# A change to a kernel

A Trainium2 kernel in raw Bass. Each change is traced through the code before it is run; then its result is given, and at the end why.

## The inputs

From the reference program:

~~~python
kernel_name = 'mk_seq_postln_d1_jaxref_r8_69b791'
~~~

The reference program's inputs, by name, type and shape:

~~~text
L0_attn_x: float32 [1, 1024, 256]
L0_attn_wq: float32 [256, 256]
L0_attn_wk: float32 [256, 64]
L0_attn_wv: float32 [256, 64]
L0_attn_wo: float32 [256, 256]
L0_ffn_router_weight: float32 [16, 256]
L0_ffn_router_bias: float32 [16]
L0_ffn_gate_up_proj: float32 [16, 256, 512]
L0_ffn_gate_up_proj_bias: float32 [16, 512]
L0_ffn_down_proj: float32 [16, 256, 256]
L0_ffn_down_proj_bias: float32 [16, 256]
~~~

## The kernel

This version passes the check below. Parts that the changes do not touch are left out, as marked.

~~~python
from contextlib import ExitStack
import numpy as np
import concourse.bass as bass
from concourse import mybir
ALU = mybir.AluOpType
ACT = mybir.ActivationFunctionType
AX = mybir.AxisListType
F32 = mybir.dt.float32
F32R = mybir.dt.float32r
BF16 = mybir.dt.bfloat16
I32 = mybir.dt.int32
U32 = mybir.dt.uint32
T, C = 1024, 256
HEADS, KV, DH = 32, 8, 8
WINDOW = 64
REP = HEADS // KV
P = 128
TILES = T // P
Q = 64
CC = C // P
FEAT = 32
GRP = 4
HALVES = KV // GRP
ROW_NEGMAX = 3 * DH
ROW_PAD = 3 * DH + 2
NEG = -1e30
E, D, TOPK = 16, 256, 4
# ... lines 28 to 32 left out
def wait_apart(eng, semaphore, value, settled, settled_value):
    eng.wait_ge(settled, settled_value)
    eng.wait_ge(semaphore, value)
def constants():
    inv = (1.0 / 10000.0 ** (np.arange(0, DH, 2, dtype=np.float32) / np.float32(DH))).astype(np.float32)
# ... lines 38 to 40 left out
    ident = np.eye(P, dtype=np.float32)
# ... lines 42 to 61 left out
def build(nc, a, out):
    with ExitStack() as ctx:
# ... lines 64 to 68 left out
        ident = sb("ident", [P, P])
# ... lines 70 to 82 left out
        logits = sb("logits", [P, TILES, E])
        router = sb("router", [P, CC, E])
        router_b = sb("router_b", [1, E])
        ones_row = sb("ones_row", [1, P])
# ... lines 87 to 109 left out
        q_t = [sb(f"q_t{p}", [P, 2, HALVES * REP, Q], F32R) for p in range(2)]
        q_max = [sb(f"q_max{p}", [P, 2, HALVES * REP, Q], F32R) for p in range(2)]
# ... lines 112 to 114 left out
        z_tile = [sb(f"z_tile{p}", [P, C]) for p in range(2)]
# ... lines 116 to 118 left out
        neg_max = sb("neg_max", [P, 8, GRP])
        max_rows = sb("max_rows", [P, 8, GRP, FEAT], F32R)
        probs = [sb(f"probs{i}", [P, 512]) for i in range(4)]
        o_tok = sb("o_tok", [P, 16, FEAT])
        o_inv = sb("o_inv", [P, 16])
        o_norm = sb("o_norm", [P, 16, DH])
        o_parts = sb("o_parts", [P, 16, FEAT], F32R)
        o_back = [sb(f"o_back{i}", [P, 16 * FEAT]) for i in range(2)]
        o_t = sb("o_t", [P, HALVES * REP, P], F32R)
# ... lines 128 to 134 left out
        zT_own = sb("zT_own", [P, CC, P])
        bank = [ctx.enter_context(nc.psum_tensor(f"bank{i}", [P, 512], F32)) for i in range(8)]
        b_mix, b_qt, b_o, b_s1, b_s2 = bank[0], bank[1:3], bank[3], bank[4:6], bank[6:8]
# ... lines 138 to 205 left out
        def ffn_tensor(pe):
# ... lines 207 to 235 left out
            def score_bias():
# ... lines 237 to 242 left out
                for b in (6, 7, 4, 5):
                    for tile in range(2):
                        t = 2 * ((b - 6) % 4) + tile
                        m = pe.matmul(bank[b][:, tile * C:(tile + 1) * C], scores_t[:, t * P:(t + 1) * P], down_b[:, :],
                                      start=True, stop=True)
                    m.then_inc(s["bias_done"], 1)
            def expert(e, i, k, first=False, last=False):
                unit(e, k, 0, 0)
                unit(e, k, 0, 1)
                if first:
# ... lines 253 to 258 left out
            pe.wait_ge(s["zT_lo_ready"], TILES)
            experts(pe, expert)
            down(E - 1, 1, 1)
        def ffn_scalar(act):
            def gelu(e, c, h, first):
                n = 4 * e + 2 * c + h
                act.wait_ge(s["gate_ready"], n + 1)
                if not (first and c == 0):
                    act.wait_ge(s["hid_ready"], n - 1)
                act.activation(glu[h][:, :], gate[h][:, :], ACT.Gelu_apprx_sigmoid).then_inc(s["glu_ready"], 1)
            def hi_of_hidden(e, c, h):
                n = 4 * e + 2 * c + h
                act.wait_ge(s["hid_ready"], n + 1)
                if not (isinstance(e, int) and e == 0):
                    act.wait_ge(s["y_done"], 4 * (e - 1) + 2 * c + 2)
                act.activation(hid_hi[c][:, h, :], hid[h][:, :], ACT.Copy).then_inc(s["hid_hi_ready"], 1)
            def split_up(e, i, k, early=False):
# ... lines 276 to 278 left out
                act.activation(w_up_hi[k][:, :, :], w_up[k][:, :, :], ACT.Copy).then_inc(s["w_up_hi_ready"], 1)
            def split_down(e, k, early=False):
                if not early:
                    act.wait_ge(s["y_done"], 4 * (e - 1))
                act.activation(w_dn_hi[k][:, :, :], w_dn[k][:, :, :], ACT.Copy).then_inc(s["w_dn_hi_ready"], 1)
            def expert(e, i, k, first=False, last=False):
                for c in range(2):
                    for h in range(2):
                        gelu(e, c, h, first)
                        hi_of_hidden(e, c, h)
                        if not last and (c, h) == (0, 0):
                            split_up(e + 1, i + k, 1 - k, first)
                        if not last and (c, h) == (0, 1):
                            split_down(e + 1, 1 - k, first)
# ... lines 293 to 297 left out
            for h in range(2):
                m = act.activation(scores_t[:, h * 512:(h + 1) * 512], bank[4 + h][0:E, :], ACT.Copy)
            m.then_inc(s["scores_t_ready"], 1)
            experts(act, expert)
        def ffn_vector(dve):
            def route_weights():
                dve.wait_ge(s["logits_ready"], TILES)
                for t in range(TILES):
                    dve.max(top_val[:, t, :], logits[:, t, :]).then_inc(s["top_done"], 1)
                dve.wait_ge(s["top_done"], TILES)
                for t in range(TILES):
                    dve.max_index(top_idx[:, t, :], top_val[:, t, :], logits[:, t, :]).then_inc(s["top_done"], 1)
                dve.tensor_tensor(top_rel[:, :, :], top_val[:, :, 0:TOPK],
                                  top_val[:, :, 0:1].broadcast_to([P, TILES, TOPK]), ALU.subtract).then_inc(s["top_rel_ready"], 1)
# ... lines 312 to 314 left out
                for r in range(TOPK):
                    m = dve.tensor_tensor(top_hot[:, :, r, :],
                                          expert_no.rearrange("p (o e) -> p o e", o=1).broadcast_to([P, TILES, E]),
                                          top_idx_f[:, :, r:r + 1].broadcast_to([P, TILES, E]), ALU.is_equal)
                m.then_inc(s["hot_ready"], 1)
                dve.wait_ge(s["top_exp_ready"], 1)
                dve.tensor_reduce(top_sum[:, :], top_exp[:, :, :], AX.X, ALU.add).then_inc(s["top_sum_ready"], 1)
# ... lines 322 to 324 left out
                dve.tensor_tensor(top_w[:, :, :], top_exp[:, :, :],
                                  top_inv[:, :].rearrange("p (t o) -> p t o", o=1).broadcast_to([P, TILES, TOPK]), ALU.mult
# ... lines 327 to 329 left out
                for r in range(TOPK):
                    m = dve.tensor_tensor(top_hot_w[:, :, r, :], top_hot[:, :, r, :],
                                          top_w[:, :, r:r + 1].broadcast_to([P, TILES, E]), ALU.mult)
                m.then_inc(s["hot_w_ready"], 1)
                dve.wait_ge(s["hot_w_ready"], 1)
                dve.tensor_reduce(scores_e[:, :, :], top_hot_w[:, :, :, :].rearrange("p t r e -> p t e r"), AX.X, ALU.add
                                  ).then_inc(s["scores_ready"], 1)
            def start_acc():
                dve.wait_ge(s["z_ready"], TILES)
                for i, b in enumerate((6, 7, 4, 5)):
                    dve.wait_ge(s["bias_done"], i + 1)
                    t = 2 * ((b - 6) % 4)
                    dve.tensor_tensor(acc[:, t:t + 2, :], bank[b][:, :].rearrange("p (t c) -> p t c", t=2), z_res[:, t:t + 2, :],
                                      ALU.add).then_inc(s["acc_ready"], 1)
                dve.wait_ge(s["acc_ready"], 4)
                dve.sem_inc(s["y_free"], 4)
            def gate_up(e, c, h, first):
                n = 4 * e + 2 * c + h
                dve.wait_ge(s["gu_done"], n + 1)
                if not (first and c == 0):
                    dve.wait_ge(s["glu_ready"], n - 1)
                dve.tensor_scalar(gate[h][:, :], bank[2 * h][:, :], up_b[:, bass.ds(e, 1), h:h + 1].rearrange("p o b -> p (o b)"),
                                  LIMIT, ALU.add, ALU.min).then_inc(s["gate_ready"], 1)
                dve.tensor_scalar(up[h][:, :], bank[2 * h + 1][:, :], up_b[:, bass.ds(e, 1), 2 + h:3 + h].rearrange("p o b -> p (o b)"),
                                  LIMIT, ALU.add, ALU.min).then_inc(s["gu_free"], 1)
                dve.wait_ge(s["gu_free"], n + 3)
                dve.tensor_scalar(up1[h][:, :], up[h][:, :], -LIMIT, 1.0, ALU.max, ALU.add).then_inc(s["up1_ready"], 1)
            def hidden(e, c, h, first=False):
# ... lines 358 to 360 left out
                if not (first and c == 0):
                    dve.wait_ge(s["hid_lo_ready"], n - 1)
                dve.tensor_tensor(hid[h][:, :], up1[h][:, :], glu[h][:, :], ALU.mult).then_inc(s["hid_ready"], 1)
            def accumulate(e, c):
                for pair in range(2):
# ... lines 366 to 368 left out
                    for tile in range(2):
                        t = 4 * c + 2 * pair + tile
                        i = dve.scalar_tensor_tensor(acc[:, t, :], bank[4 + 2 * c + pair][:, tile * C:(tile + 1) * C],
                                                     scores_e[:, t, bass.ds(e, 1)], acc[:, t, :], ALU.mult, ALU.add)
# ... lines 373 to 375 left out
            def expert(e, i, k, first=False, last=False):
                for c in range(2):
                    for h in range(2):
                        gate_up(e, c, h, first)
                        hidden(e, c, h, first)
                        if h == 0 and not first:
                            accumulate(e - 1, c)
                        if first and (c, h) == (0, 1):
# ... lines 384 to 391 left out
            def apply(c):
                dve.wait_ge(s["out_rstd_ready"], c + 1)
                for t in range(4 * c, 4 * c + 4):
                    dve.tensor_scalar(z_res[:, t, :], acc[:, t, :], out_mv[:, t, 0:1], out_rstd[:, t:t + 1],
                                      ALU.subtract, ALU.mult).then_inc(s["out_ready"], 1)
# ... lines 397 to 399 left out
            accumulate(E - 1, 0)
            finish(0)
            accumulate(E - 1, 1)
# ... lines 403 to 405 left out
        def ffn_gpsimd(pool):
            def lo_of_hidden(e, c, h):
                n = 4 * e + 2 * c + h
                pool.wait_ge(s["hid_hi_ready"], n + 1)
                pool.tensor_tensor(hid_lo[c][:, h, :], hid[h][:, :], hid_hi[c][:, h, :].bitcast(F32), ALU.subtract
                                   ).then_inc(s["hid_lo_ready"], 1)
            def split_up(e, k):
                pool.wait_ge(s["w_up_hi_ready"], e + 1)
                pool.tensor_tensor(w_up_lo[k][:, :, :], w_up[k][:, :, :], w_up_hi[k][:, :, :].bitcast(F32), ALU.subtract
                                   ).then_inc(s["w_up_ready"], 1)
            def split_down(e, k):
                pool.wait_ge(s["w_dn_hi_ready"], e + 1)
                pool.tensor_tensor(w_dn_lo[k][:, :, :], w_dn[k][:, :, :], w_dn_hi[k][:, :, :].bitcast(F32), ALU.subtract
                                   ).then_inc(s["w_ready"], 1)
            def expert(e, i, k, first=False, last=False):
# ... lines 421 to 427 left out
            def roots(c):
                t = slice(4 * c, 4 * c + 4)
                pool.wait_ge(s["out_mv_ready"], 4 * c + 4)
                pool.tensor_tensor(out_var[:, t], out_mv[:, t, 1], c_eps.broadcast_to([P, 4]), ALU.add
                                   ).then_inc(s["out_var_ready"], 1)
                pool.wait_ge(s["out_var_ready"], c + 1)
                pool.tensor_tensor(out_rstd[:, t], out_var[:, t], c_minus_half.broadcast_to([P, 4]), ALU.pow
                                   ).then_inc(s["out_rstd_ready"], 1)
            split_up(0, 0)
            split_down(0, 0)
            experts(pool, expert)
            roots(0)
            roots(1)
# ... lines 441 to 451 stand in the diff
                sp.dma_start(xT[p][:, :, :], a["x_t"].rearrange("(c p) (t n) -> p t c n", p=P, n=P)[:, t, :, :]
                             ).then_inc(s[f"xT_in{p}"], 16)
            load_tile(0, 0)
            sp.dma_start(w_qkv[:, :, :], a["w_qkv"].rearrange("(c p) n -> p c n", p=P)).then_inc(s["qkv_w_in"], 16)
# ... lines 456 to 459 left out
            sp.dma_start(ident[:, :], a["c_ident"]).then_inc(s["consts_in"], 16)
# ... lines 461 to 463 left out
            sp.dma_start(router[:, :, :], a["router_t"].rearrange("(c p) e -> p c e", p=P)).then_inc(s["router_in"], 16)
            sp.dma_start(router_b[:, :], a["router_b"]).then_inc(s["router_in"], 16)
            with sp.Fori(1, TILES // 2) as i:
# ... lines 467 to 470 left out
        @block.tensor
        def _(pe):
            def qkv(t, p):
                pe.wait_ge(s["xT_ready"], t + 1)
                n = 0
                for c in range(CC):
                    for x, w in ((xT_hi, w_qkv_hi), (xT_lo, w_qkv_hi), (xT_hi, w_qkv_lo)):
                        m = pe.matmul(b_mix[:, 0:QKV], x[p][:, c, :], w[:, c, :], start=n == 0, stop=n == 3 * CC - 1)
                        n += 1
                m.then_inc(s["qkv_done"], 1)
            def transpose_qk(t, p):
                pe.wait_ge(s["qk_lo_ready"], t + 1)
                pe.wait_ge(s["qk_dup_ready"], t + 1)
                for h in range(HALVES):
                    for j in range(REP):
                        f = (h * REP + j) * GRP
                        m = pe.transpose(b_qt[h][:, j * P:(j + 1) * P], qk_parts[p][:, f:f + GRP, :].bitcast(F32), ident[:, :])
                    m.then_inc(s["q_transposed"], 1)
                pe.wait_ge(s["v_psum_read"], t + 1)
                for h in range(HALVES):
                    f = HEADS + h * GRP
# ... lines 492 to 498 stand in the diff
                    pe.wait_ge(s["k_lead_ready"], t + 1)
                if not (early and n < 2):
                    pe.wait_ge(s["max_done"], 8 * t + n - 1)
                b = b_s1[n % 2]
                pe.matmul(b[:, :], ident_b[:, :], mask[:, 0, :], start=True, stop=False)
                j = h * REP + 2 * pp
# ... lines 505 to 522 stand in the diff
                pe.matmul(b[:, :], ident_b[:, :], mask[:, 1, :], start=True, stop=False)
                for g in range(2):
                    m = pe.matmul(b[:, g * 256:(g + 1) * 256], k_t[p][:, h * GRP + 2 * gp + g, qt * Q:qt * Q + P],
# ... lines 526 to 541 stand in the diff
                pe.wait_ge(s["o_t_ready"], 2 * t + 2)
                for j in range(HALVES * REP):
                    m = pe.matmul(b_mix[:, 0:C], o_t[:, j, :], w_o3[:, j, :], start=j == 0, stop=j == HALVES * REP - 1)
                m.then_inc(s["attn_done"], 1)
# ... lines 546 to 558 stand in the diff
                qkv(0, 0)
                pe.wait_ge(s["const_ready"], 1)
# ... lines 561 to 612 stand in the diff
        def _(act):
            def v_copies(t, p, early):
                act.wait_ge(s["rope_terms"], t + 1)
                if not early:
                    act.wait_ge(s["pv_done"], 8 * (t - 1))
                v = b_mix[:, C + KV * DH:QKV].rearrange("p (k d) -> p k d", d=DH)
                act.activation(v_own[p][:, :, 0:DH], v, ACT.Copy)
                act.activation(v_lead[p][Q:P, :, 0:DH], v[0:Q], ACT.Copy).then_inc(s["v_psum_read"], 1)
            def q_copies(t, p):
                for h in range(HALVES):
                    act.wait_ge(s["q_transposed"], 2 * t + h + 1)
                    act.activation(q_t[p][:, :, h * REP:(h + 1) * REP, :],
                                   b_qt[h][:, :].rearrange("p (j s q) -> p s j q", j=REP, s=2), ACT.Copy
                                   ).then_inc(s["q_t_ready"], 1)
            def exponentials(t, n, early):
                act.wait_ge(s["s2_done"], 8 * t + n + 1)
                if not (early and n < 4):
# ... lines 630 to 654 stand in the diff
                if not first:
                    act.wait_ge(s["v_psum_read"], t + 1)
                act.activation(v_lead[p][0:Q, :, 0:DH], (v_own[1 - p] if not first else v_zero)[Q:P, :, 0:DH], ACT.Copy
                               ).then_inc(s["v_ready"], 1)
            v_zero = v_own[1]
            def head():
# ... lines 661 to 704 stand in the diff
                    dve.wait_ge(s["k_transposed"], t - 1)
                parts = qk_parts[p]
                dve.tensor_copy(parts[:, :, 0:DH], roped[:, :, :]).then_inc(s["qk_hi_ready"], 1)
                dve.wait_ge(s["qk_hi_ready"], t + 1)
                dve.tensor_tensor(parts[:, 0:HEADS, 2 * DH:3 * DH], roped[:, 0:HEADS, :],
                                  parts[:, 0:HEADS, 0:DH].bitcast(F32), ALU.subtract)
                dve.tensor_tensor(parts[:, HEADS:QK_HEADS, DH:2 * DH], roped[:, HEADS:QK_HEADS, :],
                                  parts[:, HEADS:QK_HEADS, 0:DH].bitcast(F32), ALU.subtract).then_inc(s["qk_lo_ready"], 1)
            def k_copies(t, p, early):
                dve.wait_ge(s["k_transposed"], t + 1)
                if not early:
                    dve.wait_ge(s["s2_done"], 8 * (t - 1))
                    dve.wait_ge(s["k_lead_ready"], t)
                for h in range(HALVES):
                    m = dve.tensor_tensor(
                        k_t[p][:, h * GRP:(h + 1) * GRP, WINDOW:WINDOW + P],
                        b_mix[:, h * P:(h + 1) * P].rearrange("p (o n) -> p o n", o=1).broadcast_to([P, GRP, P]),
                        group_of.rearrange("p (g o) -> p g o", o=1).broadcast_to([P, GRP, P]), ALU.mult)
                m.then_inc(s["k_t_ready"], 1)
            def row_max(t, n):
# ... lines 725 to 770 stand in the diff
                if not first:
                    dve.wait_ge(s["z_ready"], t)
                dve.tensor_tensor(resid[:, :], b_mix[:, 0:C], x_res[:, bass.ds(t, 1), :].rearrange("p o c -> p (o c)"), ALU.add
                                  ).then_inc(s["resid_ready"], 1)
                dve.wait_ge(s["resid_ready"], t + 1)
                dve.bn_stats(stats[:, :], resid[:, :]).then_inc(s["stats_ready"], 1)
                wait_apart(dve, s["stats_ready"], t + 1, s["x_in"], 16)
                dve.bn_aggr(mean_var[:, :], stats[:, :]).then_inc(s["mean_var_ready"], 1)
            def setup():
# ... lines 780 to 782 left out
                dve.tensor_tensor(w_qkv_lo[:, :, :], w_qkv[:, :, :], w_qkv_hi[:, :, :].bitcast(F32), ALU.subtract
                                  ).then_inc(s["w_qkv_ready"], 1)
                dve.wait_ge(s["consts_in"], 80)
                dve.tensor_copy(ident_b[:, :], ident[:, :])
                dve.tensor_copy(mask[:, :, :], mask_f[:, :, :]).then_inc(s["const_ready"], 1)
                dve.wait_ge(s["presets"], 1)
            def setup_late():
                dve.wait_ge(s["o_w_in"], 16)
                dve.tensor_copy(w_o_hi[:, :, :], w_o[:, :, :]).then_inc(s["w_o_hi_ready"], 1)
                dve.wait_ge(s["w_o_hi_ready"], 1)
                dve.scalar_tensor_tensor(w_o3[:, :, :], w_o_hi[:, :, :].bitcast(F32), lo_row, w_o[:, :, :],
                                         ALU.mult, ALU.add).then_inc(s["w_o_ready"], 1)
# ... lines 795 to 825 stand in the diff
            def copy(to, from_, shape):
                return pool.tensor_tensor(to, from_, c_one.rearrange("p (a b) -> p a b", a=1).broadcast_to(shape), ALU.mult)
            def split_x(t, half_t, p, early):
                if not early:
                    pool.wait_ge(s["qkv_done"], t - 1)
                pool.wait_ge(s[f"xT_in{p}"], 16 * half_t + 16)
                copy(xT_hi[p][:, :, :], xT[p][:, :, :], [P, CC, P]).then_inc(s["xT_hi_ready"], 1)
                pool.wait_ge(s["xT_hi_ready"], t + 1)
                pool.tensor_tensor(xT_lo[p][:, :, :], xT[p][:, :, :], xT_hi[p][:, :, :].bitcast(F32), ALU.subtract
                                   ).then_inc(s["xT_ready"], 1)
            def duplicate_hi(t, p, early):
# ... lines 837 to 841 left out
                copy(parts[:, HEADS:QK_HEADS, 2 * DH:3 * DH], roped[:, HEADS:QK_HEADS, :], [P, KV, DH]
                     ).then_inc(s["qk_dup_ready"], 1)
            def carry_keys(t, p, early):
                if not early:
                    pool.wait_ge(s["s2_done"], 8 * (t - 1))
                pool.wait_ge(s["k_t_ready"], t)
                copy(k_t[p][:, :, 0:WINDOW], k_t[1 - p][:, :, P:P + WINDOW].bitcast(F32), [P, KV, WINDOW]
                     ).then_inc(s["k_lead_ready"], 1)
            def root(t):
                n = ROOT_STEPS * t
                def step(k, out_, x, y, op):
# ... lines 853 to 864 stand in the diff
                                   ALU.subtract).then_inc(s["zT_lo_ready"], 1)
            def head():
                pool.memset(ones_row[:, :], 1.0)
                for c, value in ((c_eps, EPS), (c_minus_half, -0.5), (c_minus_one, -1.0), (c_one, 1.0)):
                    pool.memset(c, value)
                for v in (*v_lead, *v_own):
                    pool.memset(v[:, :, :], 0.0)
                pool.memset(o_parts[:, :, :].bitcast(F32), 0.0)
# ... lines 873 to 878 stand in the diff
                pool.wait_ge(s["consts_in"], 80)
                for parts in qk_parts:
                    m = pool.tensor_copy(parts[:, :, 3 * DH:FEAT], qk_const[:, :, :])
                m.then_inc(s["qk_const_ready"], 1)
                pool.tensor_copy(k_t[0][:, :, 0:WINDOW],
# ... lines 884 to 899 stand in the diff
           "c_rope", "c_ident", "c_mask", "c_small", "c_qk")
def kernel(L0_attn_x, L0_attn_wq, L0_attn_wk, L0_attn_wv, L0_attn_wo, L0_ffn_router_weight, L0_ffn_router_bias,
           L0_ffn_gate_up_proj, L0_ffn_gate_up_proj_bias, L0_ffn_down_proj, L0_ffn_down_proj_bias):
# ... lines 903 to 905 left out
    wq = np.asarray(L0_attn_wq).reshape(C, HALVES, GRP, REP, DH).transpose(0, 1, 3, 2, 4).reshape(C, C)
    wo = np.asarray(L0_attn_wo).reshape(HALVES, GRP, REP, DH, C).transpose(0, 2, 1, 3, 4)
    wo3 = np.zeros((HALVES, REP, GRP, FEAT, C), wo.dtype)
    for r in range(3):
        wo3[:, :, :, r * DH:(r + 1) * DH] = wo
    gu = np.asarray(L0_ffn_gate_up_proj).reshape(E, C, D, 2).transpose(0, 1, 3, 2).reshape(E, C, 2 * D)
    gub = np.asarray(L0_ffn_gate_up_proj_bias).reshape(E, CC, P, 2).transpose(2, 0, 3, 1).reshape(P, E, 4)
    arrays = {
        "x": x, "x_t": x.T, "w_qkv": np.concatenate([wq, np.asarray(L0_attn_wk), np.asarray(L0_attn_wv)], 1),
        "w_o": wo3.reshape(HALVES * REP * P, C), "router_t": np.asarray(L0_ffn_router_weight).T,
        "router_b": np.asarray(L0_ffn_router_bias)[None, :], "w_up": gu, "w_dn": np.asarray(L0_ffn_down_proj),
# ... lines 917 to 921 left out
    out = nc.dram_tensor("out", (1, T, C), F32, kind="ExternalOutput").ap()
# ... lines 923 to 925 left out
~~~

## The check

Each version is built for the chip and then run in the instruction-level simulator with its race detector on. The run must end, and the outputs must be finite and agree with the reference within bounds. A version can fail by a data race, a semaphore race, a deadlock, NaN or inf, wrong values, a read of memory that it has not written, or a refusal by the build. The simulator fills memory that was never written with NaN and refuses most reads of bytes that still belong to an earlier tile.

## Change 1, to the kernel above

~~~diff
--- before.py
+++ after.py
@@ -441,11 +441,13 @@
         block = ctx.enter_context(nc.Block())
         def iterations(eng, head, iteration):
             head()
-            iteration(0, 0, 0, has_route=False)
-            with eng.Fori(0, TILES // 2 - 1) as i:
+            iteration(0, 0, 0, first=True, early=True)
+            iteration(1, 0, 1, early=True)
+            with eng.Fori(1, TILES // 2 - 1) as i:
+                iteration(2 * i, i, 0)
                 iteration(2 * i + 1, i, 1)
-                iteration(2 * i + 2, i + 1, 0)
-            iteration(TILES - 1, TILES // 2 - 1, 1, has_front=False)
+            iteration(TILES - 2, TILES // 2 - 1, 0, ahead=False)
+            iteration(TILES - 1, TILES // 2 - 1, 1, front=False, ahead=False)
         @block.sync
         def _(sp):
             def load_tile(t, p):
@@ -492,7 +494,7 @@
                     m = pe.transpose(b_mix[:, h * P:(h + 1) * P], qk_parts[p][:, f:f + GRP, :].bitcast(F32), ident[:, :])
                 m.then_inc(s["k_transposed"], 1)
             def scores_for_max(t, p, n, early):
-                qt, h, pp = n // 4, n // 2 % 2, n % 2
+                h, qt, pp = n // 4, n // 2 % 2, n % 2
                 if n == 0:
                     pe.wait_ge(s["q_t_ready"], 2 * t + 2)
                     pe.wait_ge(s["k_t_ready"], t + 1)
@@ -505,18 +507,16 @@
                 pe.matmul(b[:, :], q_t[p][:, qt, j:j + 2, :].rearrange("p j q -> p (j q)"),
                           k_t[p][:, h * GRP:(h + 1) * GRP, qt * Q:qt * Q + P], start=False, stop=True
                           ).then_inc(s["s1_done"], 1)
-            def transpose_max(t):
-                pe.wait_ge(s["max_rows_ready"], t + 1)
-                for h in range(HALVES):
-                    for qt in range(2):
-                        for pp in range(2):
-                            m = pe.transpose(b_qt[h][:, (2 * qt + pp) * P:(2 * qt + pp + 1) * P],
-                                             max_rows[:, qt * 4 + h * 2 + pp, :, :].bitcast(F32), ident[:, :])
-                    m.then_inc(s["max_transposed"], 1)
+            def transpose_max(t, h):
+                pe.wait_ge(s["max_rows_ready"], 2 * t + h + 1)
+                for block in range(4):
+                    m = pe.transpose(b_qt[h][:, block * P:(block + 1) * P], max_rows[:, 4 * h + block, :, :].bitcast(F32),
+                                     ident[:, :])
+                m.then_inc(s["max_transposed"], 1)
             def scores(t, p, n, early):
-                qt, h, gp = n // 4, n // 2 % 2, n % 2
-                if n == 0:
-                    pe.wait_ge(s["q_max_ready"], 2 * t + 2)
+                h, qt, gp = n // 4, n // 2 % 2, n % 2
+                if n % 4 == 0:
+                    pe.wait_ge(s["q_max_ready"], 2 * t + h + 1)
                 if not (early and n < 2):
                     pe.wait_ge(s["exp_done"], 8 * t + n - 1)
                 b = b_s2[n % 2]
@@ -526,16 +526,16 @@
                                   q_max[p][:, qt, h * REP:(h + 1) * REP, :], start=False, stop=g == 1)
                 m.then_inc(s["s2_done"], 1)
             def values(t, p, n, early):
-                qt, h, gp = n // 4, n // 2 % 2, n % 2
+                h, qt, gp = n // 4, n // 2 % 2, n % 2
                 if n == 0:
                     pe.wait_ge(s["v_ready"], t + 1)
                 if n % 4 == 0 and not (early and n == 0):
-                    pe.wait_ge(s["o_tok_ready"], 2 * t + qt)
+                    pe.wait_ge(s["o_tok_ready"], 2 * t + h)
                 pe.wait_ge(s["exp_done"], 8 * t + n + 1)
                 v = (v_lead, v_own)[qt][p]
                 for g in range(2):
                     r = (2 * gp + g) * FEAT
-                    m = pe.matmul(b_o[r:r + FEAT, h * 256:(h + 1) * 256], v[:, h * GRP + 2 * gp + g, :],
+                    m = pe.matmul(b_o[r:r + FEAT, qt * 256:(qt + 1) * 256], v[:, h * GRP + 2 * gp + g, :],
                                   probs[n % 4][:, g * 256:(g + 1) * 256], start=True, stop=True)
                 m.then_inc(s["pv_done"], 1)
             def out_proj(t):
@@ -546,13 +546,13 @@
             def transpose_z(t, p):
                 pe.wait_ge(s["z_ready"], t + 1)
                 for c in range(CC):
-                    m = pe.transpose(b_mix[:, c * P:(c + 1) * P], z_tile[p][:, c * P:(c + 1) * P], ident[:, :])
+                    m = pe.transpose(b_qt[1][:, c * P:(c + 1) * P], z_tile[p][:, c * P:(c + 1) * P], ident[:, :])
                 m.then_inc(s["z_transposed"], 1)
             def route(t):
                 pe.wait_ge(s["zT_hi_ready"], t + 1)
                 for c in range(CC):
-                    pe.matmul(b_mix[:, 0:E], zT_own[:, c, :], router[:, c, :], start=c == 0, stop=False)
-                pe.matmul(b_mix[:, 0:E], ones_row[:, :], router_b[:, :], start=False, stop=True
+                    pe.matmul(b_qt[1][:, 0:E], zT_own[:, c, :], router[:, c, :], start=c == 0, stop=False)
+                pe.matmul(b_qt[1][:, 0:E], ones_row[:, :], router_b[:, :], start=False, stop=True
                           ).then_inc(s["logits_done"], 1)
             def head():
                 pe.wait_ge(s["w_qkv_ready"], 1)
@@ -561,52 +561,63 @@
                 transpose_qk(0, 0)
                 for n in range(8):
                     scores_for_max(0, 0, n, True)
-                transpose_max(0)
+                    if n == 4:
+                        transpose_max(0, 0)
+                pe.wait_ge(s["k_t_ready"], 1)
+                qkv(1, 1)
+                transpose_max(0, 1)
                 pe.wait_ge(s["w_o_ready"], 1)
                 pe.wait_ge(s["router_in"], 32)
-            def iteration(t, half_t, p, has_route=True, has_front=True):
-                early = not has_route
-                if has_front:
-                    if has_route:
-                        pe.wait_ge(s["resid_ready"], t)
-                    else:
-                        pe.wait_ge(s["k_t_ready"], 1)
-                    qkv(t + 1, 1 - p)
-                scores(t, p, 0, early)
-                scores(t, p, 1, early)
+            def iteration(t, half_t, p, first=False, early=False, front=True, ahead=True):
+                scores(t, p, 0, first)
+                scores(t, p, 1, first)
                 for n in range(3):
-                    values(t, p, n, early)
-                    scores(t, p, n + 2, early)
-                if has_front:
+                    values(t, p, n, first)
+                    scores(t, p, n + 2, first)
+                if front:
                     transpose_qk(t + 1, 1 - p)
                 for n in range(3, 8):
-                    values(t, p, n, early)
+                    values(t, p, n, first)
                     if n + 2 < 8:
-                        scores(t, p, n + 2, early)
-                    if has_front:
-                        scores_for_max(t + 1, 1 - p, n - 3, False)
-                if has_route:
-                    if has_front:
-                        pe.wait_ge(s["k_t_ready"], t + 2)
-                    transpose_z(t - 1, 1 - p)
-                if has_front:
-                    for n in range(5, 8):
-                        scores_for_max(t + 1, 1 - p, n, False)
-                        if n == 5 and has_route:
-                            route(t - 1)
-                elif has_route:
-                    route(t - 1)
-                if has_route:
-                    pe.wait_ge(s["logits_ready"], t)
-                else:
-                    pe.wait_ge(s["k_t_ready"], 2)
-                out_proj(t)
-                if has_front:
-                    transpose_max(t + 1)
+                        scores(t, p, n + 2, first)
+                    if n == 6 and not first:
+                        if front:
+                            pe.wait_ge(s["k_t_ready"], t + 2)
+                        else:
+                            pe.wait_ge(s["resid_ready"], t - 1)
+                        out_proj(t - 1)
+                    if n > 3 and front:
+                        scores_for_max(t + 1, 1 - p, n - 4, False)
+                if not early:
+                    transpose_z(t - 2, p)
+                if front:
+                    scores_for_max(t + 1, 1 - p, 4, False)
+                    transpose_max(t + 1, 0)
+                    scores_for_max(t + 1, 1 - p, 5, False)
+                if not early:
+                    route(t - 2)
+                if ahead:
+                    if first:
+                        pe.wait_ge(s["k_t_ready"], 2)
+                    else:
+                        pe.wait_ge(s["resid_ready"], t)
+                    qkv(t + 2, p)
+                if front:
+                    scores_for_max(t + 1, 1 - p, 6, False)
+                    scores_for_max(t + 1, 1 - p, 7, False)
+                    if not early:
+                        pe.wait_ge(s["logits_ready"], t - 1)
+                    transpose_max(t + 1, 1)
             iterations(pe, head, iteration)
-            pe.wait_ge(s["resid_ready"], TILES)
+            pe.wait_ge(s["logits_ready"], TILES - 2)
+            transpose_z(TILES - 2, 0)
+            pe.wait_ge(s["resid_ready"], TILES - 1)
+            out_proj(TILES - 1)
+            route(TILES - 2)
+            pe.wait_ge(s["logits_ready"], TILES - 1)
             transpose_z(TILES - 1, 1)
             route(TILES - 1)
+            pe.wait_ge(s["resid_ready"], TILES)
             pe.wait_ge(s["logits_ready"], TILES)
             ffn_tensor(pe)
         @block.scalar
@@ -630,25 +641,28 @@
                     act.wait_ge(s["pv_done"], 8 * t + n - 3)
                 act.activation(probs[n % 4][:, :], b_s2[n % 2][:, :], ACT.Exp, scale=float(DH) ** -0.5
                                ).then_inc(s["exp_done"], 1)
-            def normalised(t, p, early):
+            def normalised(t, p):
                 act.wait_ge(s["rstd_step"], ROOT_STEPS * t + ROOT_STEPS)
                 act.activation(z_tile[p][:, :], resid[:, :], ACT.Identity, bias=shift[:, :], scale=rstd[:, :])
                 act.activation(z_res[:, bass.ds(t, 1), :].rearrange("p o c -> p (o c)"), resid[:, :], ACT.Identity,
                                bias=shift[:, :], scale=rstd[:, :]).then_inc(s["z_ready"], 1)
-            def o_copy(t, qt, early):
-                act.wait_ge(s["o_back_ready"], 2 * t + qt + 1)
-                if not early and qt == 0:
+            def o_copy(t, h, early):
+                act.wait_ge(s["o_back_ready"], 2 * t + h + 1)
+                if not early and h == 0:
                     act.wait_ge(s["attn_done"], t)
-                act.activation(o_t[:, :, qt * Q:(qt + 1) * Q], o_back[qt][:, :].rearrange("p (j q) -> p j q", q=Q), ACT.Copy
+                act.activation(o_t[:, h * REP:(h + 1) * REP, :].rearrange("p j (s q) -> p j s q", s=2),
+                               o_back[h][:, :].rearrange("p (s j q) -> p j s q", s=2, j=REP), ACT.Copy
                                ).then_inc(s["o_t_ready"], 1)
-            def z_copies(t):
+            def z_copies(t, tail=False):
                 act.wait_ge(s["z_transposed"], t + 1)
-                zp = b_mix[:, 0:C].rearrange("p (c n) -> p c n", c=CC)
+                if tail:
+                    act.wait_ge(s["zT_lo_ready"], t)
+                zp = b_qt[1][:, 0:C].rearrange("p (c n) -> p c n", c=CC)
                 act.activation(zT_own[:, :, :], zp, ACT.Copy).then_inc(s["zT_own_ready"], 1)
                 act.activation(zT_hi[:, :, bass.ts(t, P)], zp, ACT.Copy).then_inc(s["zT_hi_ready"], 1)
             def logits_copy(t):
                 act.wait_ge(s["logits_done"], t + 1)
-                act.activation(logits[:, bass.ds(t, 1), :], b_mix[:, 0:E].rearrange("p (o e) -> p o e", o=1), ACT.Copy
+                act.activation(logits[:, bass.ds(t, 1), :], b_qt[1][:, 0:E].rearrange("p (o e) -> p o e", o=1), ACT.Copy
                                ).then_inc(s["logits_ready"], 1)
             def front_v(t, p, first, early):
                 v_copies(t, p, early)
@@ -661,44 +675,50 @@
                 act.wait_ge(s["presets_v"], 1)
                 front_v(0, 0, True, True)
                 q_copies(0, 0)
-            def iteration(t, half_t, p, has_route=True, has_front=True):
-                early = not has_route
-                exponentials(t, 0, early)
-                exponentials(t, 1, early)
-                if has_front:
-                    front_v(t + 1, 1 - p, False, early)
+            def iteration(t, half_t, p, first=False, early=False, front=True, ahead=True):
+                exponentials(t, 0, first)
+                exponentials(t, 1, first)
+                if front:
+                    front_v(t + 1, 1 - p, False, first)
                 for n in range(2, 5):
-                    exponentials(t, n, early)
-                if has_front:
+                    exponentials(t, n, first)
+                if front:
                     q_copies(t + 1, 1 - p)
-                for n in range(5, 8):
-                    exponentials(t, n, early)
-                o_copy(t, 0, early)
-                o_copy(t, 1, early)
-                if has_route:
-                    z_copies(t - 1)
-                    logits_copy(t - 1)
-                normalised(t, p, early)
+                exponentials(t, 5, first)
+                exponentials(t, 6, first)
+                exponentials(t, 7, first)
+                o_copy(t, 0, first)
+                if not early:
+                    z_copies(t - 2)
+                if not first:
+                    normalised(t - 1, 1 - p)
+                if not early:
+                    logits_copy(t - 2)
+                o_copy(t, 1, first)
             iterations(act, head, iteration)
-            z_copies(TILES - 1)
+            z_copies(TILES - 2, tail=True)
+            logits_copy(TILES - 2)
+            normalised(TILES - 1, 1)
+            z_copies(TILES - 1, tail=True)
             logits_copy(TILES - 1)
             ffn_scalar(act)
         @block.vector
         def _(dve):
-            def rope_qk(t, p, early):
+            def rope_terms(t):
                 dve.wait_ge(s["qkv_done"], t + 1)
                 qk = b_mix[:, 0:QK_HEADS * DH].rearrange("p (h d) -> p h d", d=DH)
                 hd = DH // 2
                 tab = rope[:, bass.ds(t, 1), :]
                 def table(lo, n):
                     return tab[:, :, lo:lo + n].broadcast_to([P, QK_HEADS, n])
-                if not early:
-                    dve.wait_ge(s["qk_dup_ready"], t)
                 dve.tensor_tensor(rope_a[:, :, :], qk, table(0, DH), ALU.mult)
                 dve.tensor_tensor(rope_b[:, :, 0:hd], qk[:, :, hd:DH], table(DH, hd), ALU.mult)
                 dve.tensor_tensor(rope_b[:, :, hd:DH], qk[:, :, 0:hd], table(DH + hd, hd), ALU.mult
                                   ).then_inc(s["rope_terms"], 1)
+            def rope_qk(t, p, early):
                 dve.wait_ge(s["rope_terms"], t + 1)
+                if not (isinstance(t, int) and t == 0):
+                    dve.wait_ge(s["qk_dup_ready"], t)
                 dve.tensor_tensor(roped[:, :, :], rope_a[:, :, :], rope_b[:, :, :], ALU.add).then_inc(s["rope_sum"], 1)
                 dve.wait_ge(s["rope_sum"], t + 1)
                 if not early:
@@ -725,46 +745,38 @@
                 dve.wait_ge(s["s1_done"], 8 * t + n + 1)
                 dve.tensor_reduce(neg_max[:, n, :], b_s1[n % 2][:, :].rearrange("p (g k) -> p g k", g=GRP),
                                   AX.X, ALU.max, negate=True).then_inc(s["max_done"], 1)
-            def max_parts(t, first):
-                dve.wait_ge(s["max_done"], 8 * t + 8)
+            def max_parts(t, h, first):
+                dve.wait_ge(s["max_done"], 8 * t + 4 * h + 4)
                 if not first:
-                    dve.wait_ge(s["max_transposed"], 2 * t)
-                dve.tensor_copy(max_rows[:, :, :, ROW_NEGMAX:ROW_NEGMAX + 1], neg_max[:, :, :].rearrange("p n (g o) -> p n g o", o=1)
-                                ).then_inc(s["max_hi_ready"], 1)
-                dve.wait_ge(s["max_hi_ready"], t + 1)
-                dve.tensor_tensor(max_rows[:, :, :, ROW_NEGMAX + 1:ROW_NEGMAX + 2],
-                                  neg_max[:, :, :].rearrange("p n (g o) -> p n g o", o=1),
-                                  max_rows[:, :, :, ROW_NEGMAX:ROW_NEGMAX + 1].bitcast(F32), ALU.subtract
+                    dve.wait_ge(s["max_transposed"], 2 * t + h - 1)
+                rows, value = max_rows[:, 4 * h:4 * h + 4], neg_max[:, 4 * h:4 * h + 4, :].rearrange("p n (g o) -> p n g o", o=1)
+                dve.tensor_copy(rows[:, :, :, ROW_NEGMAX:ROW_NEGMAX + 1], value).then_inc(s["max_hi_ready"], 1)
+                dve.wait_ge(s["max_hi_ready"], 2 * t + h + 1)
+                dve.tensor_tensor(rows[:, :, :, ROW_NEGMAX + 1:ROW_NEGMAX + 2], value,
+                                  rows[:, :, :, ROW_NEGMAX:ROW_NEGMAX + 1].bitcast(F32), ALU.subtract
                                   ).then_inc(s["max_rows_ready"], 1)
-            def add_max(t, p, early):
-                for h in range(HALVES):
-                    dve.wait_ge(s["max_transposed"], 2 * t + h + 1)
-                    if not early and h == 0:
-                        dve.wait_ge(s["s2_done"], 8 * (t - 1))
-                    dve.tensor_tensor(q_max[p][:, :, h * REP:(h + 1) * REP, :],
-                                      b_qt[h][:, :].rearrange("p (s j q) -> p s j q", s=2, j=REP),
-                                      q_t[p][:, :, h * REP:(h + 1) * REP, :].bitcast(F32), ALU.add
-                                      ).then_inc(s["q_max_ready"], 1)
-            def normalise(t, qt, first):
-                n = 2 * t + qt
-                dve.wait_ge(s["pv_done"], 8 * t + 4 * qt + 4)
+            def add_max(t, p, h, early):
+                dve.wait_ge(s["max_transposed"], 2 * t + h + 1)
+                if not early and h == 0:
+                    dve.wait_ge(s["s2_done"], 8 * (t - 1))
+                dve.tensor_tensor(q_max[p][:, :, h * REP:(h + 1) * REP, :],
+                                  b_qt[h][:, :].rearrange("p (s j q) -> p s j q", s=2, j=REP),
+                                  q_t[p][:, :, h * REP:(h + 1) * REP, :].bitcast(F32), ALU.add
+                                  ).then_inc(s["q_max_ready"], 1)
+            def take_values(t, h, first):
+                n = 2 * t + h
+                dve.wait_ge(s["pv_done"], 8 * t + 4 * h + 4)
+                if not (first and h == 0):
+                    dve.wait_ge(s["o_norm_ready"], n)
                 dve.transpose(o_tok[:, :, :].rearrange("p b f -> p (b f)"), b_o[:, :]).then_inc(s["o_tok_ready"], 1)
                 dve.wait_ge(s["o_tok_ready"], n + 1)
                 dve.reciprocal(o_inv[:, :], o_tok[:, :, DH]).then_inc(s["o_inv_ready"], 1)
-                dve.wait_ge(s["o_inv_ready"], n + 1)
-                dve.tensor_tensor(o_norm[:, :, :], o_tok[:, :, 0:DH],
-                                  o_inv[:, :].rearrange("p (b o) -> p b o", o=1).broadcast_to([P, 16, DH]), ALU.mult
-                                  ).then_inc(s["o_norm_ready"], 1)
-                dve.wait_ge(s["o_norm_ready"], n + 1)
-                dve.tensor_copy(o_parts[:, :, 0:DH], o_norm[:, :, :]).then_inc(s["o_hi_ready"], 1)
-                dve.tensor_copy(o_parts[:, :, 2 * DH:3 * DH], o_norm[:, :, :])
-                dve.wait_ge(s["o_hi_ready"], n + 1)
-                dve.tensor_tensor(o_parts[:, :, DH:2 * DH], o_norm[:, :, :], o_parts[:, :, 0:DH].bitcast(F32), ALU.subtract
-                                  ).then_inc(s["o_parts_ready"], 1)
+            def give_back(t, h, first):
+                n = 2 * t + h
                 dve.wait_ge(s["o_parts_ready"], n + 1)
                 if not first:
                     dve.wait_ge(s["o_t_ready"], n - 1)
-                dve.transpose(o_back[qt][:, :], o_parts[:, :, :].rearrange("p b f -> p (b f)").bitcast(F32)
+                dve.transpose(o_back[h][:, :], o_parts[:, :, :].rearrange("p b f -> p (b f)").bitcast(F32)
                               ).then_inc(s["o_back_ready"], 1)
             def residual(t, first):
                 dve.wait_ge(s["attn_done"], t + 1)
@@ -795,31 +807,51 @@
                 dve.wait_ge(s["x_in"], 16)
             def head():
                 setup()
+                rope_terms(0)
                 rope_qk(0, 0, True)
                 setup_late()
                 k_copies(0, 0, True)
                 for n in range(8):
                     row_max(0, n)
-                max_parts(0, True)
-                add_max(0, 0, True)
-            def iteration(t, half_t, p, has_route=True, has_front=True):
-                first = not has_route
-                if has_front:
+                    if n == 3:
+                        max_parts(0, 0, True)
+                    if n == 5:
+                        add_max(0, 0, 0, True)
+                max_parts(0, 1, True)
+                rope_terms(1)
+                add_max(0, 0, 1, True)
+            def iteration(t, half_t, p, first=False, early=False, front=True, ahead=True):
+                if front:
                     rope_qk(t + 1, 1 - p, first)
+                take_values(t, 0, first)
+                if front:
                     k_copies(t + 1, 1 - p, first)
-                normalise(t, 0, first)
-                if has_front:
-                    for n in range(8):
-                        row_max(t + 1, n)
-                        if n == 4:
-                            normalise(t, 1, first)
-                    max_parts(t + 1, False)
-                else:
-                    normalise(t, 1, first)
-                residual(t, first)
-                if has_front:
-                    add_max(t + 1, 1 - p, first)
+                    row_max(t + 1, 0)
+                    row_max(t + 1, 1)
+                give_back(t, 0, first)
+                if front:
+                    row_max(t + 1, 2)
+                if not first:
+                    residual(t - 1, early)
+                if front:
+                    row_max(t + 1, 3)
+                    max_parts(t + 1, 0, False)
+                take_values(t, 1, first)
+                if front:
+                    row_max(t + 1, 4)
+                    add_max(t + 1, 1 - p, 0, first)
+                    row_max(t + 1, 5)
+                give_back(t, 1, first)
+                if front:
+                    row_max(t + 1, 6)
+                    row_max(t + 1, 7)
+                    max_parts(t + 1, 1, False)
+                if ahead:
+                    rope_terms(t + 2)
+                if front:
+                    add_max(t + 1, 1 - p, 1, first)
             iterations(dve, head, iteration)
+            residual(TILES - 1, False)
             ffn_vector(dve)
         @block.gpsimd
         def _(pool):
@@ -853,12 +885,22 @@
                     pool.tensor_tensor(out_, x, y, op).then_inc(s["rstd_step"], 1)
                     pool.wait_ge(s["rstd_step"], n + k)
                 pool.wait_ge(s["mean_var_ready"], t + 1)
-                if not (isinstance(t, int) and t == 0):
-                    pool.wait_ge(s["z_ready"], t)
                 step(1, var_eps[:, :], mean_var[:, 1:2], c_eps, ALU.add)
                 step(2, rstd[:, :], var_eps[:, :], c_minus_half, ALU.pow)
                 step(3, mean_rstd[:, :], mean_var[:, 0:1], rstd[:, :], ALU.mult)
                 step(4, shift[:, :], mean_rstd[:, :], c_minus_one, ALU.mult)
+            def normalise(t, h, first):
+                n = 2 * t + h
+                inv = o_inv[:, :].rearrange("p (b o) -> p b o", o=1).broadcast_to([P, 16, DH])
+                pool.wait_ge(s["o_inv_ready"], n + 1)
+                if not (first and h == 0):
+                    pool.wait_ge(s["o_back_ready"], n)
+                for part in (0, 2):
+                    pool.tensor_tensor(o_parts[:, :, part * DH:(part + 1) * DH], o_tok[:, :, 0:DH], inv, ALU.mult)
+                pool.tensor_tensor(o_norm[:, :, :], o_tok[:, :, 0:DH], inv, ALU.mult).then_inc(s["o_norm_ready"], 1)
+                pool.wait_ge(s["o_norm_ready"], n + 1)
+                pool.tensor_tensor(o_parts[:, :, DH:2 * DH], o_norm[:, :, :], o_parts[:, :, 0:DH].bitcast(F32), ALU.subtract
+                                   ).then_inc(s["o_parts_ready"], 1)
             def lo_of_z(t):
                 pool.wait_ge(s["zT_hi_ready"], t + 1)
                 pool.tensor_tensor(zT_lo[:, :, bass.ts(t, P)], zT_own[:, :, :], zT_hi[:, :, bass.ts(t, P)].bitcast(F32),
@@ -873,6 +915,7 @@
                 pool.memset(max_rows[:, :, :, :].bitcast(F32), 0.0).then_inc(s["presets"], 1)
                 pool.wait_ge(s["presets"], 1)
                 split_x(0, 0, 0, True)
+                split_x(1, 0, 1, True)
                 for v in (*v_lead, *v_own):
                     m = pool.memset(v[:, :, DH:DH + 1], 1.0)
                 m.then_inc(s["presets_v"], 1)
@@ -884,16 +927,21 @@
                                  key_pad.rearrange("p (k o) -> p k o", o=1).broadcast_to([P, KV, WINDOW])
                                  ).then_inc(s["k_lead_ready"], 1)
                 duplicate_hi(0, 0, True)
-            def iteration(t, half_t, p, has_route=True, has_front=True):
-                first = not has_route
-                if has_front:
-                    split_x(t + 1, half_t + p, 1 - p, first)
+            def iteration(t, half_t, p, first=False, early=False, front=True, ahead=True):
+                if front:
                     duplicate_hi(t + 1, 1 - p, first)
                     carry_keys(t + 1, 1 - p, first)
-                if has_route:
-                    lo_of_z(t - 1)
-                root(t)
+                normalise(t, 0, first)
+                if ahead:
+                    split_x(t + 2, half_t + 1, p, False)
+                if not first:
+                    root(t - 1)
+                normalise(t, 1, first)
+                if not early:
+                    lo_of_z(t - 2)
             iterations(pool, head, iteration)
+            lo_of_z(TILES - 2)
+            root(TILES - 1)
             lo_of_z(TILES - 1)
             ffn_gpsimd(pool)
 _INPUTS = ("x", "x_t", "w_qkv", "w_o", "router_t", "router_b", "w_up", "w_dn", "up_b", "down_b",
~~~

### Trace

**Step 1. The hunks in order.**
- `iterations`: peels tiles 0, 1, TILES-2 and TILES-1. The loop covers i = 1..2 (tiles 2 to 5) with TILES = 8.
- PE `scores_for_max`, `scores`, `values`: n now walks half h outermost, then qt. `b_o` columns are chosen by qt. `q_max_ready` and `o_tok_ready` count per half.
- PE `transpose_max(t, h)`: one half per call, into `b_qt[h]`.
- `transpose_z`, `route`, `z_copies`, `logits_copy`: moved from `b_mix` to `b_qt[1]`.
- PE head and iteration: `qkv` runs two tiles ahead, `out_proj` one behind, z and route two behind.
- ACT: `o_copy` per half, with new views of `o_t` and `o_back`; `z_copies` gains `tail`; `normalised` runs one behind.
- DVE: `rope_terms` split off, `max_parts` and `add_max` per half, `normalise` split into `take_values` and `give_back`.
- Pool: `normalise` added, `split_x` two ahead, the `z_ready` wait in `root` removed, `lo_of_z` two behind.

**Step 2. Does `b_mix` keep one owner at a time?** `qkv(t+2)` writes it at the end of iteration t. `rope_terms(t+2)` reads it, and `v_copies` waits on `rope_terms`. `transpose_qk` waits on `v_psum_read`. `k_copies(t+1)` then raises `k_t_ready` to t+2, for which `out_proj(t-1)` waits. `residual(t-1)` raises `resid_ready` to t, and the next `qkv` waits for that. In tile 0 there is no residual, and `k_t_ready` 2 stands in. The chain is closed at the first trip, at a middle one, and at tile 7 through `resid_ready` t-1 = 6.

**Step 3. Does `b_qt[1]` collide?** `scores(t, 4)` waits for `q_max_ready` 2t+2, so `add_max(t, 1)` has read both banks before `transpose_qk(t+1)`. `scores_for_max(t+1, 0)` waits for `q_t_ready` 2t+4, so the q copies are finished before `transpose_z(t-2)`. `route` waits on `zT_hi_ready`, and `transpose_max(t+1, 1)` on `logits_ready` t-1. In the tail, `logits_ready` 6 precedes `transpose_z(6)` and 7 precedes `transpose_z(7)`. The Trainium skill's PSUM page makes two engines in one bank and quadrant at the same time a collision; these waits keep them apart.

**Step 4. Can removing `z_ready` from `root` let `rstd` or `shift` be overwritten early?** `root(t-1)` waits for `mean_var_ready` t. `residual(t-1)` produced that after `dve.wait_ge(s["z_ready"], t)` with its own argument t-1, so `normalised(t-2)` has finished. `residual(0, True)` skips the wait when nothing came before. The order survives transitively.

**Step 5. `zT_own` without a wait in the loop.** `z_copies(t-2)` overwrites what `lo_of_z(t-3)` reads. Pool issues that before `normalise(t, 0)`, each core taking instructions in turn. Its `o_parts_ready` leads through `give_back(t, 0)` to `o_copy(t, 0)`, ahead of `z_copies`. The tail waits explicitly on `zT_lo_ready` 6 and 7.

**Step 6. Pool's `normalise`.** Its operands `o_tok`, `o_inv`, `o_norm` and `o_parts` all lie in SBUF, so the PSUM ban does not apply. `take_values` waits for `o_norm_ready` n before overwriting `o_tok`; `normalise` waits for `o_back_ready` n before overwriting `o_parts`. For tile 0, half 1, n = 1: both wait for 1, which half 0 supplies.

**Step 7. Is there a cycle?** In iteration t, DVE runs `rope_qk`, then `take_values(t, 0)`, which needs `pv_done` 8t+4. PE reaches `values(t, 3)` after `transpose_qk(t+1)`, which needs only `rope_qk`. `row_max` 2 needs the score issued after `out_proj(t-1)`, whose `o_t_ready` 2t comes from the previous ACT iteration. `scores_for_max` 4 needs three row maxima, all ahead of `residual`. `scores_for_max` 6 stands behind `qkv(t+2)`, needing `resid_ready` t and `split_x(t+2)`; Pool does the latter before `root`. In the head, `transpose_max(0, 0)` follows four row maxima. No cycle appears. The SP loop's body and the load of tile 1 are left out, so the supply for `split_x(1, 0, 1, True)` cannot be read.

**Step 8. Per-half maxima.** Block 4h + 2qt + pp goes to column block 2qt + pp of `b_qt[h]`, so its columns are (s j q), as `add_max` reads them. `max_transposed` 2t+h-1 is the preceding tile's same half: tile 1, half 0 gives 1. The order agrees.

**Step 9. What layout reaches `o_back[h]`?** In `values`, the output columns are `qt * 256:(qt + 1) * 256`, and `probs` has columns (j q) from `q_max[p][:, qt, h * REP:(h + 1) * REP, :]`. Hence `b_o` columns are s·256 + j·64 + q. The two DVE transposes and the normalisation keep that column order, so `o_back[h]` is (s j q).

**Step 10. Does `o_copy` put it into `o_t` correctly?** The output is `o_t[:, h * REP:(h + 1) * REP, :].rearrange("p j (s q) -> p j s q", s=2)`, of shape [128, 4, 2, 64]. The input is `o_back[h][:, :].rearrange("p (s j q) -> p s j q", s=2, j=REP)`, of shape [128, 2, 4, 64]. The dimensions are in different orders. Both contain 512 elements per partition, and each view walks a contiguous run. Paired in streaming order, output element j'·128 + s'·64 + q receives input element s·256 + j·64 + q with 4s + j = 2j' + s'.

By hand: (j', s') = (0, 0) takes (s, j) = (0, 0), which is right. (0, 1) takes (0, 1), so the second 64 tokens of repeat 0 receive repeat 1 of the first 64 tokens. (1, 0) takes (0, 2), and (2, 0) takes (1, 0). Only the first and last of the eight blocks are right.

**Step 11. Could `out_proj` undo this?** It uses `o_t[:, j, :]` as 128 tokens against `w_o3[:, j, :]`, with j = h·REP + repeat. That needs token index s·64 + q in each row, as `q_copies` does by naming both sides p s j q. Nothing restores the order. Heads and tokens are mixed in every tile, and the attention output is finite but wrong.

**Step 12. Could the build stop it instead?** The shapes [128, 4, 2, 64] and [128, 2, 4, 64] differ, and a shape check in the builder would refuse the instruction. No printed line settles whether `activation` compares shapes or only element counts. The neighbouring code matches shapes carefully on ACT and DVE, which leaves refusal a serious alternative.

**Step 13. Weighing.** The synchronisation traced holds on every schedule. The fault is the dimension order in `o_copy`, certain on every tile. By the printed access patterns the copy should run and permute six of eight blocks per half, so the forecast is wrong values, with a build refusal over unequal shapes as the nearest rival.

Verdict before the run: it gives wrong values (chance of passing: 4 in 100).

### Result

The version passed the check.

## Why change 1 passed

A near version failed with a data race:

~~~text
RaceCondition: Single-core race (core 0)
WRITE(zT_own) without proper synchronization with prior op READ(zT_own) which is Pool instruction #160, but this WRITE is only synchronized with Pool instructions through #159.
Prior Instruction I-3504 :  PL TensorTensor wait:S[zT_hi_ready]>=6 out=[dt.float32r@zT_lo_set+640:[[2048, 128], [1024, 2], [1, 128]]] in=[dt.float32@zT_own_set:[[256, 128], [1, 256]], dt.float32@zT_hi_set+640:[[2048, 128], [1024, 2], [1, 128]]] op=AluOpType.subtract  update:S[zT_lo_ready]++1
[cut]
~~~

From that version to this one:

~~~diff
--- before.py
+++ after.py
@@ -654,6 +654,8 @@
                                o_back[h][:, :].rearrange("p (s j q) -> p j s q", s=2, j=REP), ACT.Copy
                                ).then_inc(s["o_t_ready"], 1)
-            def z_copies(t):
+            def z_copies(t, tail=False):
                 act.wait_ge(s["z_transposed"], t + 1)
+                if tail:
+                    act.wait_ge(s["zT_lo_ready"], t)
                 zp = b_qt[1][:, 0:C].rearrange("p (c n) -> p c n", c=CC)
                 act.activation(zT_own[:, :, :], zp, ACT.Copy).then_inc(s["zT_own_ready"], 1)
@@ -695,8 +697,8 @@
                 o_copy(t, 1, first)
             iterations(act, head, iteration)
-            z_copies(TILES - 2)
+            z_copies(TILES - 2, tail=True)
             logits_copy(TILES - 2)
             normalised(TILES - 1, 1)
-            z_copies(TILES - 1)
+            z_copies(TILES - 1, tail=True)
             logits_copy(TILES - 1)
             ffn_scalar(act)
~~~

The near version broke at `zT_own`, a single buffer that ACT fills in `z_copies` and Pool reads in `lo_of_z`.

In the loop, `lo_of_z(t - 3)` stands before `normalise(t, 0)` on Pool. `o_parts_ready`, `give_back(t, 0)` and `o_copy(t, 0, first)` carry that order to ACT before `z_copies(t - 2)`.

The tail lacks this link. In iteration 7, `lo_of_z(5)` follows `normalise(7, 1)`, while ACT's last link to Pool is `o_copy(7, 1)`. The near version's message fits: its read waits for `zT_hi_ready` >= 6 and writes `zT_lo_set+640`, and 640 = 5 · 128, so it is `lo_of_z(5)`, Pool #160. The unordered write is likely `z_copies(TILES - 2)`, and #159 likely the last instruction of `normalise(7, 1)`; the message names neither.

In this version `act.wait_ge(s["zT_lo_ready"], t)` waits for 6 before tile 6, exactly the increment of `lo_of_z(5)`. For tile 7 it waits for 7. There `normalised(TILES - 1, 1)` already waits for `root(7)`, which Pool issues after `lo_of_z(6)`, so the message's write is likely tile 6's only.

The deciding rule, that a write on one engine needs synchronization covering another engine's earlier read of the same buffer, comes from the message.

On a chip. No chip run of this version is shown, and a pass in the simulator leaves that open.

The trace in hindsight. Step 10 went wrong. It rested on the view `p (s j q) -> p s j q` for the input of `o_copy`, giving [128, 2, 4, 64] against [128, 4, 2, 64]. That misquotes the line: the diff of change 1, like the later diff's unchanged context, prints it as `o_back[h][:, :].rearrange("p (s j q) -> p j s q", s=2, j=REP)`. Under that reading both sides are [128, 4, 2, 64], block (j, s) receives block (s, j), and `out_proj` gets s·64 + q as step 11 requires. The pass supports it.

Step 12 took the shapes to be unequal and treated that as a possible refusal; it was the cue to check the operand's wording again, beside `q_copies`, whose two sides have the same dimension order. Step 11 followed the false reading, and the finding in step 13 falls with it. Step 7 says that `transpose_qk(t+1)` needs only `rope_qk`; the code also makes it wait for `qk_dup_ready` from Pool and `v_psum_read` from ACT, and the pass shows that no deadlock came of these.

Step 5 holds: it gave the loop's order and the tail's waits for 6 and 7. It did not say why the tail needs the wait for 6: `lo_of_z(5)` comes after the last Pool work that ACT otherwise waits for.

To carry over. When a pipelined loop is peeled and a consumer becomes the last instruction of its iteration, check that the first overwrite in the tail still has a wait covering that consumer, since an order carried by the next iteration's work is gone there.
